# A change to a kernel

A Trainium2 kernel in raw Bass for eight cores. Each change is traced through the code before it is run; then its result is given, and at the end why.

## The inputs

From the reference program:

~~~python
kernel_name = 'mk_sandwich_d1_jaxref_1024_ff8ea4'
~~~

The reference program's inputs, by name, type and shape, before any split over the cores:

~~~text
L0_attn_x: float32 [2, 8192, 1024]
L0_attn_A_log: float32 [1024, 16]
L0_attn_W_B: float32 [16, 1024]
L0_attn_W_C: float32 [1024, 16]
L0_attn_D_skip: float32 [1024]
L0_attn_log_dt: float32 [1024]
L0_attn_W_in: float32 [2048, 1024]
L0_attn_b_in: float32 [2048]
L0_attn_W_out: float32 [1024, 1024]
L0_attn_b_out: float32 [1024]
L0_attn_ln_g: float32 [1024]
L0_attn_ln_b: float32 [1024]
L0_ffn_w1: float32 [4096, 1024]
L0_ffn_conv_w: float32 [4096, 1, 3]
L0_ffn_conv_b: float32 [4096]
L0_ffn_w2: float32 [1024, 4096]
~~~

## The kernel

This version passes the check below. Parts that the changes do not touch are left out, as marked.

~~~python
import numpy as np
import concourse.bass as bass
import concourse.mybir as mybir
from concourse.bass_utils import run_bass_kernel_spmd
F32 = mybir.dt.float32
BF16 = mybir.dt.bfloat16
F16 = mybir.dt.float16
F8 = mybir.dt.float8e4
I8 = mybir.dt.int8
AF = mybir.ActivationFunctionType
ALU = mybir.AluOpType
AXX = mybir.AxisListType.X
NB, L, D, S = 2, 8192, 1024, 16
DH = 4096
QPC = 4
TOWN = L // QPC
TLOC = TOWN + 2
KD = D // 128
# ... lines 19 to 30 left out
TC = 410
NTC = 5
NOWN = NTC
RUNS = [None] * NOWN + [(4 * i, 4 * i + 4) for i in range(12)]
NRUN = len(RUNS)
ROWT = TLOC + 127
# ... lines 37 to 48 left out
CHUNK_AT = {i + 1: v for i, v in RUN_AT.items() if v >= NOWN}
CHUNK_AT[0] = NOWN
STAT_AT = {i + 1: v for i, v in RUN_AT.items() if v < NOWN}
SEQ = [0, 1, 2, NOWN] + [RUN_AT[i] for i in sorted(RUN_AT)]
# ... lines 53 to 58 left out
BANK5 = [("stat", 1), ("stat", 2), ("chunk", NOWN)]
# ... lines 60 to 92 left out
class Signal:
# ... lines 94 to 98 left out
    def up(self, *key, by=1):
        self.n += by
        self.found[key] = self.n
        self.found["end"] = self.n
        return self.sem, by
    def dma(self, *key):
        return self.up(*key, by=16)
    def at(self, *key):
        return self.sem, self.known.get(key, 1)
    def last(self):
        return self.sem, self.n
    def end(self):
        return self.sem, self.known.get("end", 1)
# ... lines 112 to 115 left out
def write_program(known):
    nc = bass.Bass("TRN2", target_bir_lowering=False)
    signals = {}
    def sig(name):
        if name not in signals:
            signals[name] = Signal(nc, name, known)
        return signals[name]
    def DT(n, sh, dt=F32, kind="ExternalInput"):
        return nc.dram_tensor(n, sh, dt, kind=kind).ap()
    d_xo = DT("xo", [TLOC, D])
    d_xt = DT("xo_t", [128, KD * TLOC])
# ... lines 127 to 149 left out
    s_sz = nc.dram_tensor("s_sz", [D, TLOC], F32).ap()
    s_x2 = nc.dram_tensor("s_x2", [TLOC, D], F32).ap()
# ... lines 152 to 154 left out
    s_xm = nc.dram_tensor("s_xm", [S, TLOC], F32).ap()
# ... lines 156 to 170 left out
    def at(name, shape, dt_, size):
        addr = place[0]
        place[0] = (addr + size + 31) // 32 * 32
        return nc.alloc_sbuf_tensor_at(name, shape, dt_, offset=addr)
# ... lines 175 to 217 left out
    sb_xr = at("f_xr", [128, 2 * KD * 512], F32, 2 * KD * 512 * 4)
# ... lines 219 to 223 left out
    sb_xt = at("f_xt", [128, 2 * KD * TC], F32, 2 * KD * TC * 4)
    sb_ab = at("f_ab", [128, 4 * TC], F32, 4 * TC * 4)
    sb_mt = at("f_mt", [128, D], F32, D * 4)
    top = nc.sbuf_usable_end
    sb_o = over("f_o", [128, 3 * TC], F32, (top - 3 * TC * 4) // 32 * 32)
# ... lines 229 to 237 left out
    sb_xm32 = over("f_xm32", [80, TLOC], F32, zone4)
# ... lines 239 to 244 left out
    sb_xms = at("b_xms", [80, TLOC], BF16, TLOC * 2)
# ... lines 246 to 248 left out
    sb_y = at("b_y", [128, 3 * TC], F32, 3 * TC * 4)
    gst = (TC * 4 + 31) // 32 * 32
    gz_at = [gz_low, gz_low + gst] + [place[0] + i * gst for i in range(4)]
    place[0] = zone4 + 12288
    assert gz_at[-1] + TC * 4 <= place[0]
# ... lines 254 to 258 left out
    sb_gz = [over(f"b_gz{i}", [128, TC], F32, a) for i, a in enumerate(gz_at)]
    assert gz_at[-1] + TC * 4 <= top
# ... lines 261 to 301 left out
    psum = nc.alloc_psum_tensor("psum", [128, 4096], F32).ap()
# ... lines 303 to 309 left out
    VC = dict(ldt=0, gc=8, bc=16, binx=24, binz=32, dsk=40)
    def vc(name, i=0, n=1):
        return sb_vec.ap()[:, VC[name] + i:VC[name] + i + n]
    def wscale(i):
        return colw[:, 50 + i:51 + i]
    def capd(dram_ap, off, dims):
        return bass.AP(dram_ap.tensor, off, dims)
    def caps(h, off, dims):
        return bass.AP(h.ap().tensor, off, dims)
# ... lines 319 to 329 left out
    def c_over_s(h, width, off, n):
        return caps(h, off, [[width, 128], [0, S], [1, n]])
    def s_over_c(h, width, off, n):
        return caps(h, off, [[width, 128], [1, S], [0, n]])
    PIECES = ((0, 0, 0, 128), (1, 128, 0, 128), (2, 256, 0, 128), (3, 384, 102, 26))
    def run_x(v):
        if v < NOWN:
            h, o, w, step = ((sb_xt, 0, 2 * KD * TC, TC), (sb_xt, KD * TC, 2 * KD * TC, TC),
                             (sb_xu, 2 * TC, KD * XR // 2, XR // 2),
                             (sb_xt, 0, 2 * KD * TC, TC), (sb_xt, KD * TC, 2 * KD * TC, TC))[v]
            return h, o, w, TC, step
        return sb_xr, ((v + 1) % 2) * KD * 512, 2 * KD * 512, 512, 512
    def run_bank(v):
        return ps[3 + POS[v] % 2] if v else ps[0]
    def rawt_of(v):
# ... lines 345 to 350 stand in the diff
    DB_T, DB_V = sig("dskip_tensor"), sig("dskip_vector")
    ST_V = sig("stack_vector")
    NATLD = [sig(f"win_nat_loaded{k}") for k in range(KD)]
    SU_T, SU_V, SU_A, LATST = sig("setup_tensor"), sig("setup_vector"), sig("setup_scalar"), sig("logat_stored")
    XRLD = [sig("run_loaded0"), sig("run_loaded1")]
    RN_T, RN_V, RN_A = sig("run_tensor"), sig("run_vector"), sig("run_scalar")
    CH_T, Q_V = sig("chunk_tensor"), sig("q_vector")
    CO_V, CO_A = sig("cols_vector"), sig("cols_scalar")
    AB_T, AB_A = sig("abc_tensor"), sig("abc_scalar")
    XTLD, XN_V, XN_A = [sig(f"xt_loaded{k}") for k in range(NTC)], sig("norm_vector"), sig("norm_scalar")
    WRLD, WS_V, WS_A = [sig("wraw_loaded0"), sig("wraw_loaded1")], sig("wsplit_vector"), sig("wsplit_scalar")
    WR2LD = [sig(f"wraw2_loaded{k}") for k in range(3)]
    WM_V = sig("wscaled_vector")
    WI_T, WI_A, XZ = sig("win_tensor"), sig("win_scalar"), [sig(f"xz_stored{k}") for k in range(3)]
    LAB, P_A, G_T, G_V = [sig("logat_bc0"), sig("logat_bc1")], sig("p_scalar"), sig("g_tensor"), sig("g_vector")
    AM_T, AM_V, AMST, TOLD = sig("am_tensor"), sig("am_vector"), sig("am_stored"), sig("toep_loaded")
    Q_A, Q_T, XM_T, XM_V = sig("q_scalar"), sig("q_tensor"), sig("xmean_tensor"), sig("xmean_vector")
    XMST, XMLD, SH_T, SH_V = sig("xmean_stored"), sig("xmean_loaded"), sig("shift_tensor"), sig("shift_vector")
    BOLD, WO_V = sig("bout_loaded"), sig("bout_vector")
    GZLD, XNLD = [sig(f"gate_z_loaded{k}") for k in range(NGZ)], [sig("xown_loaded0"), sig("xown_loaded1")]
    GT_T, GT_V, GT_A = sig("gate_tensor"), sig("gate_vector"), sig("gate_scalar")
    LN_T, LN_V, LN_A, LN_G = sig("ln_tensor"), sig("ln_vector"), sig("ln_scalar"), sig("ln_gpsimd")
    X2ST, XQST = [sig("x2_stored0"), sig("x2_stored1")], [sig("xq_stored0"), sig("xq_stored1")]
    PKLD = [sig("wabs_loaded0"), sig("wabs_loaded1")]
    WQST = [sig("wq_stored0"), sig("wq_stored1")]
    W1LD = [sig(f"w1q_loaded{k}") for k in range(8)]
    WCKLD = [sig("wquant_loaded0"), sig("wquant_loaded1")]
    W1SLD = [sig("w1s_loaded0"), sig("w1s_loaded1")]
    W2LD = [sig(f"w2raw_loaded{k}") for k in range(4)]
    QW_G, F_G = sig("wquant_gpsimd"), sig("ffn1_gpsimd")
    QW_T, QW_V, QW_A = sig("wquant_tensor"), sig("wquant_vector"), sig("wquant_scalar")
    XQLD, X2LD = [sig("xq_loaded0"), sig("xq_loaded1")], [sig("x2res_loaded0"), sig("x2res_loaded1")]
    F_T, F_V, F_A = sig("ffn1_tensor"), sig("ffn1_vector"), sig("ffn1_scalar")
    K_T, K_V, K_A = sig("hquant_tensor"), sig("hquant_vector"), sig("hquant_scalar")
    H_T, H_V, H_A, H_G = sig("ffn2_tensor"), sig("ffn2_vector"), sig("ffn2_scalar"), sig("ffn2_gpsimd")
    OUT = [sig("out_stored0"), sig("out_stored1")]
    def sc(f, t, n=1):
        return sb_sc.ap()[:, f * NT + t:f * NT + t + n]
    RS4, NB4, NMU, AM, MX, KR, KK, RC = range(8)
    FB = 9 * NT
    def fcol(w, f, i=0, n=4):
        return sb_sc.ap()[:, FB + w * 24 + f * 4 + i:FB + w * 24 + f * 4 + i + n]
    def hcolumn(t, f, n=1):
        return sb_sc.ap()[:, FB + 120 + t * 4 + f:FB + 120 + t * 4 + f + n]
    statb = sb_sc.ap()[:, FB + 184:FB + 208]
    def tile_rows(t):
# ... lines 397 to 402 stand in the diff
    def ys(lo, k, c, n):
        o = k * XR + c
        return (xl if lo else xh)[:, o:o + n]
    def wz(lo, s, k):
        o = k * XR + s * 128
        return (xl if lo else xh)[:, o:o + 128]
    def y_slot(q):
        return sb_y.ap()[:, (q % 3) * TC:(q % 3) * TC + TC]
    def y_unit(lo, q):
        u, mo = divmod(q, KD)
        return ys(lo, mo, u * TC, TC)
    def item_bank(q):
        return ps[(4, 5, 7)[q % 3]][:, 0:TC]
    def wcc_of(c):
# ... lines 417 to 453 left out
    def hq_half(tt, half):
        h, o, row, width = HQ[tt % 4]
        return caps(h, o + half * 8 * row, [[width, 128], [row, 8], [1, 256]])
    def hq_of(tt, kh):
        h, o, row, width = HQ[tt % 4]
        return caps(h, o + (kh // 2) * row + (kh % 2) * 128, [[width, 128], [1, 128]])
    def w1_of(k, mh):
        o = (mh // 16 * 8 + k) * XROW + 2560 + (mh % 16) * 128
        return sb_w1q.ap()[:, o:o + 128]
    def w1s_of(k, g):
        o = (g // 4 % 2 * 8 + k) * 2048 + 1536 + (g % 4) * 128
        return sb_w1s.ap()[:, o:o + 128]
    def sync(e):
        for t, d in ((sb_vec, d_vec), (sb_la, d_alog)):
# ... lines 468 to 473 stand in the diff
        for j in range(2):
            s_wr(e, j)
        for t, d in ((sb_rev, d_rev), (sb_sh1, d_sh1), (sb_i01, d_i01), (sb_pcol, d_pcol), (sb_zc, d_zc), (sb_cw, d_cw),
                     (sb_hcol, d_hcol)):
            e.dma_start(out=t.ap(), in_=d).then_inc(*CONST.dma())
        e.dma_start(out=s_am[:, 0:128], in_=d_zpad).then_inc(*AMST.dma())
        e.wait_ge(*SU_V.at("lat"))
        for dc in range(KD):
            e.dma_start(out=capd(s_logat, dc * 128, [[D, S], [1, 128]]), in_=sb_lat.ap()[dc * 16:(dc + 1) * 16, :]
                        ).then_inc(*LATST.dma())
# ... lines 484 to 489 stand in the diff
                if LAST[j - 3] == i:
                    s_wr(e, j)
            e.wait_ge(*WI_A.at("out", i))
            e.dma_start(out=capd(s_sz, mi * 128 * TLOC + n * TC, [[TLOC, 128], [1, TC]]),
                        in_=sb_o.ap()[:, (i % 3) * TC:(i % 3) * TC + TC]).then_inc(*XZ[i % 3].dma(i))
            if i == AT_LAB or (i + 1 in AT_P and i + 1 > min(AT_P)):
                for s in AT_P[i + 1 if i != AT_LAB else min(AT_P)]:
                    if s == 0:
                        e.wait_ge(*LATST.end())
                        e.wait_ge(*XN_V.end())
                    elif s > 1:
                        e.wait_ge(*P_A.at(s - 2))
                    e.dma_start(out=sb_lab.ap()[:, (s % 2) * D:(s % 2) * D + D],
                                in_=capd(s_logat, s * D, [[1, 1], [0, 128], [1, D]])).then_inc(*LAB[s % 2].dma(s))
            if i == AT_AM:
                e.wait_ge(*AM_V.end())
                e.dma_start(out=s_am[:, 128:256], in_=sb_amt.ap()).then_inc(*AMST.dma())
                e.wait_ge(*AMST.end())
                e.dma_start(out=caps(sb_toep, 0, [[S * NQ, 128], [NQ, S], [1, NQ]]),
                            in_=capd(s_am, 0, [[1, 128], [256, S], [1, NQ]])).then_inc(*TOLD.dma())
            if i == AT_WCT:
                e.wait_ge(*XN_V.end())
                for g in range(3):
                    e.dma_start(out=sb_wc32.ap()[32 * g:32 * g + 16, :], in_=d_wct).then_inc(*WCTLD.dma())
            if i == AT_WSUM:
                e.wait_ge(*G_V.end())
                e.dma_start(out=sb_bo.ap(), in_=d_bout).then_inc(*BOLD.dma())
            if i == AT_TOEP:
                e.wait_ge(*XM_V.end())
                for g in range(4):
                    x = sb_xmt.ap()[32 * g:32 * g + 17, :]
                    src = bass.AP(x.tensor, x.offset + 1, [[4 * NQ, 16], [NQ, 4], [1, 128]])
                    e.dma_start(out=capd(s_xm, g * TLOC + 1, [[128, 16], [4 * TLOC, 4], [1, 128]]), in_=src
                                ).then_inc(*XMST.dma())
                x = sb_xmt.ap()
                for o, col in ((0, 0), (16 * 4 * NQ + 1, TOWN + 1)):
                    src = bass.AP(x.tensor, x.offset + o, [[32 * 4 * NQ, 4], [NQ, 4], [1, 1]])
                    e.dma_start(out=capd(s_xm, col, [[TLOC, 4], [4 * TLOC, 4], [1, 1]]), in_=src,
                                allow_slow_non_contiguous=True).then_inc(*XMST.dma())
                e.wait_ge(*XMST.end())
                for g in range(5):
                    e.dma_start(out=sb_xm32.ap()[16 * g:16 * g + 16, :], in_=s_xm).then_inc(*XMLD.dma())
# ... lines 532 to 536 left out
        for t in range(NT + 3):
            if 1 <= t <= NT:
                h = tile_rows(t - 1)
                e.wait_ge(*LN_A.at("x2", t - 1))
                e.dma_start(out=capd(s_x2, (t - 1) * 128 * D, [[D, h], [1, D]]),
                            in_=sb_y4.ap()[0:h, ((t - 1) % 2) * D:((t - 1) % 2) * D + D]).then_inc(*X2ST[(t - 1) % 2].dma(t - 1))
# ... lines 543 to 551 left out
            if t in (12, 14, 16, 17):
                e.wait_ge(*GT_T.at("mm", min(t - 1, 15) if t < 17 else 16))
                for j in ((t - 12) // 2 if t < 17 else 3, (t - 12) // 2 + 4 if t < 17 else 7):
                    e.dma_start(out=caps(sb_w1q, (j // 4) * 8 * XROW + 2560 + (j % 4) * 512, [[16 * XROW, 128], [XROW, KD], [1, 512]]),
                                in_=capd(s_wq, j * 512, [[NCK * 2048, 128], [DH, KD], [1, 512]])).then_inc(*W1LD[j].dma())
# ... lines 557 to 559 left out
        for t in range(16):
            if t > 1:
                e.wait_ge(*H_V.at("out", t - 2))
                e.dma_start(out=capd(d_out, (t - 2) * 128 * D, [[D, 128], [1, D]]),
                            in_=sb_x2t.ap()[:, (t % 2) * D:(t % 2) * D + D]).then_inc(*OUT[t % 2].dma(t - 2))
                e.wait_ge(*OUT[t % 2].last())
            e.dma_start(out=sb_x2t.ap()[:, (t % 2) * D:(t % 2) * D + D],
                        in_=capd(s_x2, (1 + t * 128) * D, [[D, 128], [1, D]])).then_inc(*X2LD[t % 2].dma(t))
            if t in (1, 5, 9):
                p = (t + 3) // 4
                e.wait_ge(*F_T.at("mm", p, KH - 1))
                if p == 1:
                    e.wait_ge(*XQST[0].at(6))
                    e.wait_ge(*LN_A.at("xq", 16))
                    e.dma_start(out=capd(s_xq, 6 * 128 * KD * WU + 128, [[KD * WU, 128], [WU, KD], [1, 2]]),
                                in_=caps(sb_xq16, 0, [[2 * KD, 128], [2, KD], [1, 2]])).then_inc(*XQST[1].dma(7))
                    e.wait_ge(*XQST[1].at(7))
                s_xqld(e, p + 1)
        for t in range(14, 16):
            e.wait_ge(*H_V.at("out", t))
            e.dma_start(out=capd(d_out, t * 128 * D, [[D, 128], [1, D]]),
                        in_=sb_x2t.ap()[:, (t % 2) * D:(t % 2) * D + D]).then_inc(*OUT[t % 2].dma(t))
        e.wait_ge(*OUT[0].end())
        e.wait_ge(*OUT[1].end())
# ... lines 584 to 589 stand in the diff
    def s_xt(e, n):
        h, o, w, _, step = run_x(n)
        e.dma_start(out=caps(h, o, [[w, 128], [step, KD], [1, TC]]),
                    in_=capd(d_xt, n * TC, [[KD * TLOC, 128], [TLOC, KD], [1, TC]])).then_inc(*XTLD[n].dma())
    def wr_slot(j):
        return j % 2 if j < 8 else (j - 8) % 3
    def wr_of(j):
        return sb_wr2.ap() if wr_slot(j) == 2 else sb_wr.ap()[:, wr_slot(j) * D:wr_slot(j) * D + D]
    def wr_loaded(j):
        return (WRLD if j < 8 else WR2LD)[wr_slot(j)].at(j)
    def s_wr(e, j):
        if j > 1:
            e.wait_ge(*WS_V.at(j - 2))
        e.dma_start(out=wr_of(j), in_=d_win[8 + j]).then_inc(*WRLD[j % 2].dma(j))
    def s_gz(e, q):
# ... lines 605 to 614 left out
        e.dma_start(out=sb_gz[q % NGZ].ap(), in_=capd(s_sz, mo * 128 * TLOC + u * TC, [[TLOC, 128], [1, TC]])
                    ).then_inc(*GZLD[q % NGZ].dma(q))
    def s_xown(e, t):
        h = tile_rows(t)
        e.dma_start(out=sb_xn.ap()[0:h, (t % 2) * D:(t % 2) * D + D],
                    in_=capd(d_xo, t * 128 * D, [[D, h], [1, D]])).then_inc(*XNLD[t % 2].dma(t))
    def s_xqst(e, v):
        e.wait_ge(*LN_A.at("xq", min(4 + 2 * v, 15)))
        e.dma_start(out=s_xq[v * 128:v * 128 + 128, :], in_=sb_xqs.ap()).then_inc(*XQST[v % 2].dma(v))
    def s_xqld(e, p):
        c, n = 0, width(p)
        while c < n:
            v, o = divmod(128 * FIRST[p] + 2 - 384 + c, WU)
            m = min(WU - o, n - c)
            e.dma_start(out=caps(sb_xq, c, [[KD * WX, 128], [WX, KD], [1, m]]),
                        in_=capd(s_xq, v * 128 * KD * WU + o, [[KD * WU, 128], [WU, KD], [1, m]])).then_inc(*XQLD[p % 2].dma(p))
            c += m
    def tensor(e):
        e.wait_ge(*VECLD.end())
        e.wait_ge(*SU_V.at("dt"))
        e.matmul(ps[7][:, 0:8], ones_bc, dt[:, 0:8], start=True, stop=True).then_inc(*SU_T.up("dtsum"))
        t_sums(e)
        e.wait_ge(*SELLD.end())
        e.wait_ge(*SU_A.at("ln"))
# ... lines 639 to 644 stand in the diff
                e.matmul(ps[3 + jh][32 * g:32 * g + 32, :], sb_wbt.ap()[:, ic * 32:ic * 32 + 32],
                         sb_nat.ap()[:, ic * D + jh * 512:ic * D + jh * 512 + 512], start=ic < 4, stop=ic > 3,
                         tile_position=(0, 32 * g)).then_inc(*SU_T.up("mt"))
        e.wait_ge(*B5_V.at("stat", 0))
        for jc in range(KD):
# ... lines 650 to 656 stand in the diff
            t_run(e, v)
            t_stat(e, v)
        t_run(e, NOWN)
        t_ab(e, 1)
        for i, (mi, n) in enumerate(GROUPS):
            e.wait_ge(*WS_V.at(mi))
            if mi == 0:
                e.wait_ge(*XN_V.at("lo", n, 1))
            if i > 2:
                e.wait_ge(*WI_A.at("out", i - 3))
            for pi in range(3):
                for k in range(KD):
                    e.matmul(ps[i % 3][:, 0:TC], wz(pi == 1, mi % 3, k), xs(pi == 2, k, n * TC, TC),
                             start=pi == 0 and k == 0, stop=pi == 2 and k == KD - 1).then_inc(*WI_T.up(i))
            if i in AB_AT:
                t_ab(e, AB_AT[i])
# ... lines 673 to 686 left out
            if i == AT_DBC:
                e.wait_ge(*RN_V.end())
                for k in range(KD):
                    e.matmul(ps[3 + k // 4][:, (k % 4) * 128:(k % 4) * 128 + 128], col_bc(vc("dsk", k)), ident,
# ... lines 691 to 756 left out
        for half in range(2):
# ... lines 758 to 788 left out
    def t_item(e, q):
        u, mo = divmod(q, KD)
        c = u * TC
# ... lines 792 to 799 left out
        for pi in range(3):
            w = wxl if pi == 1 else wxh
            for k in range(KD):
                e.matmul(out, w[:, mo * D + k * 128:mo * D + k * 128 + 128], xs(pi == 2, k, c, TC),
# ... lines 804 to 806 left out
        e.matmul(out, sb_wcs.ap()[:, mo * 128:(mo + 1) * 128], sb_xms.ap()[:, c:c + TC], start=False, stop=True
                 ).then_inc(*GT_T.up("item", q))
    def t_wout(e, t, half):
        h = tile_rows(t)
        out = ps[(t % 2) * 2 + half][0:h, :]
        if half == 0:
            e.wait_ge(*GT_V.at("lo", tile_item(t)))
# ... lines 814 to 828 left out
        return sb_first.ap()
    def bank5_free(*key):
        return B5_V.at(*BANK5[BANK5.index(key) - 1])
    def t_xsum(e, v, w, out, stop, key):
        h, o, width_, n, step = run_x(v)
        for k in range(KD):
            g = k % 4
            e.matmul(out[32 * g:32 * g + 32, 0:n], w[:, k * 32:k * 32 + 32],
                     caps(h, o + k * step, [[width_, 128], [1, n]]), start=k < 4, stop=stop and k > 3,
                     tile_position=(0, 32 * g)).then_inc(*RN_T.up(key, v))
    def t_sqsum(e, v):
        n = run_x(v)[3]
        for k in range(KD):
            g = k % 4
            e.wait_ge(*RN_A.at("sq", v, k // 4))
# ... lines 844 to 850 stand in the diff
        if v == 0:
            t_xsum(e, 0, sb_mgz.ap(), ps[2], True, "x")
            return
        if POS[v] > 2:
            e.wait_ge(*RN_V.at("rawt", SEQ[POS[v] - 2]))
        e.wait_ge(*run_loaded(v))
        t_xsum(e, v, mg, run_bank(v), False, "x")
        t_sqsum(e, v)
    def t_stat(e, n):
        e.wait_ge(*(RN_V.at("rawt", n) if n else RN_V.at("sums")))
        if n == 1:
            e.wait_ge(*SU_V.at("m"))
        elif n > 1:
            e.wait_ge(*bank5_free("stat", n))
        for i, c, j, m in PIECES:
            e.matmul(ps[5][:, 8 * n + 2 * i:8 * n + 2 * i + 2], rawt_of(n)[:, c - j:c - j + 128], sb_sel.ap()[:, 16:18],
                     start=True, stop=True).then_inc(*SC_T.up(n))
    def t_own(e):
        e.wait_ge(*RN_V.at("rawt", NOWN - 1))
# ... lines 870 to 878 left out
    def t_c12(e):
# ... lines 880 to 883 left out
        for jc in range(KD):
            e.matmul(ps[5][:, 416:432], col_bc(vc("bc", jc)), sb_m.ap()[:, jc * 16:jc * 16 + 16], start=jc == 0,
                     stop=False).then_inc(*SH_T.up())
        for ic in range(KD):
            e.matmul(ps[5][:, 416:432], col_bc(vc("binx", ic)), sb_wbt.ap()[:, ic * 32:ic * 32 + 16], start=False,
                     stop=ic == KD - 1).then_inc(*SH_T.up("c12"))
    def t_shift(e):
        e.wait_ge(*CO_V.at("past"))
        for f in range(2):
            for j, (mat, c0) in enumerate(((sb_sh1.ap(), CPAST), (col_first(), CPAST - 1))):
                e.matmul(ps[5][:, 310 + f * NT:310 + (f + 1) * NT], mat, cc((R1, TM)[f], c0, c0 + NT),
                         start=j == 0, stop=j == 1).then_inc(*SH_T.up("xc"))
    def t_chunks(e, v):
        c0, c1 = RUNS[v]
        e.wait_ge(*RN_V.at("rawt", v))
        e.wait_ge(*bank5_free("chunk", v))
        for j in range(c1 - c0):
            e.matmul(ps[5][:, j * RV:j * RV + RV], rawt_of(v)[:, j * 128:j * 128 + 128],
                     sb_sel.ap(), start=True, stop=True).then_inc(*CH_T.up(v))
    def t_ab(e, n):
        e.wait_ge(*SC_G.at(n))
        if n:
            e.wait_ge(*AB_A.at(n - 1))
        for f in range(2):
            for i, c, j, m in PIECES:
                o = f * 4 * NTC + n * 4 + i
                e.matmul(ps[6 + f][:, c:c + m], col_bc(sb_cab.ap()[:, o:o + 1]), ident[:, j:j + m],
                         start=True, stop=True).then_inc(*AB_T.up(n))
    def t_g(e, s):
        e.wait_ge(*P_A.at(s))
        if s == 0:
            e.wait_ge(*CO_V.at("u"))
            e.wait_ge(*AB_A.end())
        if s > 1:
            e.wait_ge(*G_V.at(s - 2))
        for dc in range(KD):
            e.matmul(ps[6 + s % 2][:, dc * 64:dc * 64 + 64], sb_p.ap()[:, (s % 2) * D + dc * 128:(s % 2) * D + dc * 128 + 128],
                     caps(sb_u, s * NC, [[S * NC, 128], [1, 64]]), start=True, stop=True).then_inc(*G_T.up(s))
# ... lines 922 to 944 left out
    def t_rbc(e, p):
        last = FIRST[p] + TILES[p]
        e.wait_ge(*LN_V.at("rc", last))
        if p == 0:
            e.wait_ge(*GT_V.at("lo", NITEM - 1))
# ... lines 950 to 962 left out
    def t_ffn1_tile(e, p, g):
# ... lines 964 to 969 left out
        if p == 0:
            if g == 0:
                e.wait_ge(*GT_V.at("lo", NITEM - 1))
# ... lines 973 to 992 left out
    def t_kbc(e, p):
        e.wait_ge(*K_V.at("k", p))
        for i in range(TILES[p]):
            e.matmul(kbanks(p)[1][:, i * 128:i * 128 + 128], col_bc(fcol(p, 2, i, 1)), ident, start=True, stop=True
                     ).then_inc(*K_T.up("bc", p))
# ... lines 998 to 1015 left out
    def vector(e):
        e.memset(sb_one.ap(), 1.0).then_inc(*SU_V.up())
        e.memset(sb_cst.ap()[:, 0:1], -MAGIC).then_inc(*SU_V.up())
        e.memset(sb_cst.ap()[:, 1:2], -0.5).then_inc(*SU_V.up())
        e.memset(mg, 0.0).then_inc(*SU_V.up())
        e.memset(sb_sq1.ap(), 0.0).then_inc(*SU_V.up())
        e.memset(sb_first.ap(), 0.0).then_inc(*SU_V.up())
        e.wait_ge(*SU_V.last())
        e.memset(sb_first.ap()[0:1, 0:1], 1.0).then_inc(*SU_V.up())
        e.memset(sb_sq1.ap()[:, 17:18], INV1024).then_inc(*SU_V.up())
        e.memset(caps(sb_mg, 16, [[KD * 32, 128], [32, KD]]), INV1024).then_inc(*SU_V.up())
        e.memset(sb_mgz.ap(), 0.0).then_inc(*SU_V.up("zero"))
        e.memset(sb_rowt.ap()[:, TLOC:ROWT], 0.0).then_inc(*SU_V.up("pad"))
        e.wait_ge(*VECLD.end())
        e.wait_ge(*SU_A.at("dt"))
        e.tensor_scalar(dt[:, 0:8], dt[:, 0:8], 1e-4, 1.0, op0=ALU.max, op1=ALU.min).then_inc(*SU_V.up("dt"))
        e.wait_ge(*SU_V.last())
        e.tensor_scalar(dt[:, 8:16], dt[:, 0:8], -1.0, None, op0=ALU.mult).then_inc(*SU_V.up())
        e.wait_ge(*SU_V.last())
        e.wait_ge(*SU_A.at("ea"))
        for dc in range(KD):
            sl = la[:, dc * 16:(dc + 1) * 16]
            e.tensor_scalar(sl, sl, dt[:, 8 + dc:9 + dc], None, op0=ALU.mult).then_inc(*SU_V.up("la"))
        e.wait_ge(*SU_A.at("abar"))
        e.tensor_scalar(la, la, 1e-8, 1.0 - 1e-8, op0=ALU.max, op1=ALU.min).then_inc(*SU_V.up("clip"))
        e.wait_ge(*SU_T.at("dtsum"))
        e.tensor_reduce(dt[:, 16:17], ps[7][:, 0:8], axis=AXX, op=ALU.add).then_inc(*SU_V.up())
        e.wait_ge(*SU_V.last())
        e.tensor_scalar(dt[:, 16:17], dt[:, 16:17], INV1024 * INV1024, None, op0=ALU.mult).then_inc(*SU_V.up())
        v_rawt(e, 0, "sums")
# ... lines 1046 to 1051 stand in the diff
        e.wait_ge(*SU_T.at("m"))
        e.wait_ge(*RN_T.at("ones", 0))
        for jc in range(KD):
            e.tensor_scalar(mg[:, jc * 32:jc * 32 + 16], ps[5][:, jc * RV:jc * RV + 16], dt[:, 16:17], vc("gc", jc),
                            op0=ALU.mult, op1=ALU.mult).then_inc(*SU_V.up())
        e.wait_ge(*SU_V.last())
        e.tensor_copy(caps(sb_mgz, 0, [[KD * 32, 128], [32, KD], [1, 16]]), caps(sb_mg, 0, [[KD * 32, 128], [32, KD], [1, 16]])
# ... lines 1059 to 1067 stand in the diff
        v_rawt(e, 2)
        v_normlo(e, 0, 1)
        v_stat(e, 2)
        v_wlo(e, 0)
        v_rawt(e, 0)
        v_rawt(e, NOWN)
        v_norm(e, 1, 0)
        v_wlo(e, 1)
        v_norm(e, 1, 1)
        v_wlo(e, 2)
        for hh in range(2):
            v_normlo(e, 1, hh)
        for i, (mi, n) in enumerate(GROUPS):
            if i in CHUNK_AT:
                v_chunks(e, CHUNK_AT[i])
            if i in RUN_AT:
                v_rawt(e, RUN_AT[i])
# ... lines 1085 to 1090 left out
            if i in NORM_AT:
                v_norm(e, *NORM_AT[i])
# ... lines 1093 to 1109 left out
            if i == AT_DBC:
                e.tensor_tensor(sb_dsb.ap(), vc("dsk", 0, KD), vc("binx", 0, KD), op=ALU.mult).then_inc(*DB_V.up())
# ... lines 1112 to 1283 left out
    def v_rawt(e, v, key="rawt"):
        n = run_x(v)[3]
        e.wait_ge(*(RN_T.at("x", 0) if v == 0 and key == "rawt" else RN_T.at("sq", v, 1)))
        if v == 0 and key == "rawt":
            e.wait_ge(*SC_T.at(0))
            e.wait_ge(*RN_V.at("sums"))
            e.tensor_tensor(rawt_of(0), ps[2][:, 0:n], rawt_of(0), op=ALU.add).then_inc(*RN_V.up("rawt", 0))
            return
        if v > NOWN:
            e.wait_ge(*CH_T.at(v - 1))
        e.tensor_copy(rawt_of(v), run_bank(v)[:, 0:n]).then_inc(*(RN_V.up("rawt", v) if key == "rawt" else RN_V.up(key)))
# ... lines 1295 to 1346 left out
    def v_wlo(e, j):
        e.wait_ge(*WS_A.at(j))
        e.tensor_tensor(split_of(j, 1), wr3(j), split_of(j, 0), op=ALU.subtract).then_inc(*WS_V.up(j))
    def wr3(j):
        return wr_of(j).rearrange("p (k m) -> p k m", k=KD)
    def split_of(j, part):
        if j < 8:
            return caps((sb_xh, sb_xl)[part], (j % 3) * 128, [[KD * XR, 128], [XR, KD], [1, 128]])
        h = ((sb_wxh, sb_wxl) if j < 16 else (sb_woh, sb_wol))[part]
        return caps(h, (j % 8) * D, [[KD * D, 128], [128, KD], [1, 128]])
    def x_of(n, k):
        h, o, w, _, step = run_x(n)
        return caps(h, o + k * step, [[w, 128], [1, TC]])
    def ab_of(n, f):
        return sb_ab.ap()[:, (n % 2) * 2 * TC + f * TC:(n % 2) * 2 * TC + f * TC + TC]
# ... lines 1362 to 1376 stand in the diff
        if s == 0:
            e.wait_ge(*G_V.at("zero"))
        e.tensor_copy(caps(sb_cf, (s % 2) * 512 + 1, [[1024, 128], [64, KD], [1, 63]]),
                      caps(sb_a128, s, [[128, 128], [16, KD], [0, 63]])).then_inc(*G_V.up())
        e.wait_ge(*G_V.last())
        e.wait_ge(*G_T.at(s))
        e.tensor_tensor_scan(sb_h.ap()[:, s * 512:s * 512 + 512], cf, ps[6 + s % 2], 0.0, op0=ALU.mult, op1=ALU.add
                             ).then_inc(*G_V.up(s))
    def pk_of(c):
        return sb_pk.ap()[:, (c % 2) * 2048:(c % 2) * 2048 + 2048]
    def wck_of(c):
        return sb_wck[c % 4].ap()
    def mv(which, t):
        return sb_mv.ap()[:, which * 40 + 2 * t:which * 40 + 2 * t + 2]
# ... lines 1391 to 1397 left out
    def v_gate(e, q):
        e.wait_ge(*GZLD[q % NGZ].at(q))
        if q > 2:
            e.wait_ge(*GT_V.at("lo", q - 3))
# ... lines 1402 to 1404 left out
    def v_gatelo(e, q):
        e.wait_ge(*GT_A.at("hi", q))
        e.tensor_tensor(y_unit(1, q), y_slot(q), y_unit(0, q), op=ALU.subtract).then_inc(*GT_V.up("lo", q))
# ... lines 1408 to 1472 left out
    def v_h8(e, t):
        p = PASS_OF[t]
        i = t - FIRST[p]
        e.wait_ge(*(K_T.at("bc", p) if p else K_A.at("kbc", 0)))
        if t > 1:
            e.wait_ge(*K_A.at("hq", t - 2, 1))
        for half in range(2):
# ... lines 1480 to 1497 left out
        for half in range(2):
# ... lines 1499 to 1503 left out
        b = 4 + (t % 2) * 2
        rs = hcolumn(t, 0)
        x = sb_x2t.ap()[:, (t % 2) * D:(t % 2) * D + D]
        e.wait_ge(*H_A.at("x", t))
        e.scalar_tensor_tensor(x, pair(b), rs, x, op0=ALU.mult, op1=ALU.add).then_inc(*H_V.up("stt", t))
        H_V.found[("out", t)] = H_V.n
    def scalar(e):
        e.wait_ge(*VECLD.end())
        e.activation(dt[:, 0:8], vc("ldt", 0, 8), AF.Exp).then_inc(*SU_A.up("dt"))
        e.activation(la, la, AF.Exp).then_inc(*SU_A.up("ea"))
        a_sq(e, 0)
        e.wait_ge(*SU_V.at("la"))
        e.activation(la, la, AF.Exp).then_inc(*SU_A.up("abar"))
        e.wait_ge(*SU_V.at("clip"))
# ... lines 1518 to 1526 stand in the diff
        a_sq(e, NOWN)
        a_ab(e, 1)
        a_whi(e, 1)
        a_xn(e, 1, 0)
        a_whi(e, 2)
        a_sq(e, RUN_AT[0])
        a_xn(e, 1, 1)
        for i, (mi, n) in enumerate(GROUPS):
            e.wait_ge(*WI_T.at(i))
            if i > 2:
                e.wait_ge(*XZ[i % 3].at(i - 3))
            e.activation(sb_o.ap()[:, (i % 3) * TC:(i % 3) * TC + TC], ps[i % 3][:, 0:TC], AF.Silu, bias=vc("binz", mi)
                         ).then_inc(*WI_A.up("out", i))
            for j in range(3, NZ):
                if LAST[j - 3] == i:
                    a_whi(e, j)
            if i in SQ_AT:
                a_sq(e, SQ_AT[i])
# ... lines 1545 to 1614 left out
    def a_wsign(e, c):
# ... lines 1616 to 1618 left out
        e.activation(sb_wq8.ap()[:, (c % 2) * 1024:(c % 2) * 1024 + 1024], wcc_of(c), AF.Sign,
                     bias=sb_cst.ap()[:, 0:1], saturate=False).then_inc(*QW_A.up("tern", c))
# ... lines 1621 to 1623 left out
    def a_ln(e, t):
# ... lines 1625 to 1629 left out
        e.activation(sb_cc.ap()[0:h, :], y, AF.Identity, bias=sc(NMU, t)[0:h, :]).then_inc(*LN_A.up("c", t))
    def a_ln2(e, t):
        h, b = tile_rows(t), (t % 2) * D
        y = sb_y4.ap()[0:h, b:b + D]
        e.wait_ge(*LN_A.at("c", t))
        e.activation(y, y, AF.Identity, bias=sc(NB4, t)[0:h, :]).then_inc(*LN_A.up("x2", t))
    def a_quant(e, t):
        h = tile_rows(t)
        e.wait_ge(*LN_V.at("k", t))
        if t > 2:
            e.wait_ge(*LN_T.at("xq", t - 3))
        e.activation(sb_q.ap()[0:h, (t % 3) * D:(t % 3) * D + D], sb_cc.ap()[0:h, :], AF.Copy, scale=sc(KK, t)[0:h, :],
                     bias=HALF16).then_inc(*LN_A.up("q", t))
    def a_wabs(e, wi, c, ck, col):
        e.activation(ck, ck, AF.Abs, accum_out=colw[:, col:col + 1]).then_inc(*QW_A.up("absc", wi, c))
# ... lines 1645 to 1652 stand in the diff
                         caps(h, o + half * 4 * step, [[w, 128], [step, 4], [1, n]]), AF.Square
                         ).then_inc(*RN_A.up("sq", v, half))
    def a_cols(e, c0, c1, key):
        e.wait_ge(*CO_V.at("i1", key))
        e.activation(cc(R1, c0, c1), cc(V1, c0, c1), AF.Sqrt).then_inc(*CO_A.up())
        e.wait_ge(*CO_V.at("i2", key))
        e.activation(cc(V2, c0, c1), cc(V2, c0, c1), AF.Sqrt).then_inc(*CO_A.up(key))
    def a_whi(e, j):
        e.wait_ge(*wr_loaded(j))
        if 2 < j < 8:
            e.wait_ge(*WI_T.at(LAST[j - 3]))
        elif 7 < j < 16:
            if j == 8:
                e.wait_ge(*G_T.end())
                e.wait_ge(*QW_V.at("absc", NCK - 1))
            e.wait_ge(*WM_V.at(j))
        elif j == 16:
            e.wait_ge(*Q_T.end())
        e.activation(split_of(j, 0), wr3(j), AF.Copy).then_inc(*WS_A.up(j))
    def a_ab(e, n):
        e.wait_ge(*AB_T.at(n))
        if n > 1:
            e.wait_ge(*XN_V.at("x", n - 2, 1))
        for f in range(2):
            e.activation(ab_of(n, f), ps[6 + f][:, 0:TC], AF.Copy).then_inc(*AB_A.up(n))
# ... lines 1678 to 1684 stand in the diff
    def a_xq(e, t):
        h = tile_rows(t)
        e.wait_ge(*LN_T.at("xq", t))
        src = bass.AP(psq.tensor, psq.offset, [[8192, 128], [128, KD], [1, h]])
        if t == 0:
            e.wait_ge(*GT_T.at("item", NITEM - 1))
        if t < 4:
            m = 128 if t < 3 else 2
            e.activation(caps(sb_xq, t * 128, [[KD * WX, 128], [WX, KD], [1, m]]),
                         bass.AP(psq.tensor, psq.offset, [[8192, 128], [128, KD], [1, m]]), AF.Copy, bias=-HALF16
                         ).then_inc(*LN_A.up("xq" if t < 3 else "xqd", t))
        if t > 3 and t % 2 and t < 16:
            e.wait_ge(*XQST[(t - 5) // 2 % 2].at((t - 5) // 2))
        if 2 < t < 16:
            e.activation(caps(sb_xqs, (t + 1) % 2 * 128, [[KD * WU, 128], [WU, KD], [1, h]]), src, AF.Copy, bias=-HALF16
                         ).then_inc(*LN_A.up("xq", t))
        if t == 16:
            e.activation(caps(sb_xq16, 0, [[2 * KD, 128], [2, KD], [1, h]]), src, AF.Copy, bias=-HALF16
# ... lines 1703 to 1719 left out
    def a_silu(e, p, g):
        e.wait_ge(*F_V.at("conv", p, g))
        e.activation(hs_of(p, g), hs_of(p, g), AF.Silu, bias=cwb[:, 96 + g:97 + g]).then_inc(*F_A.up("silu", p, g))
# ... lines 1723 to 1730 left out
    def a_ffn1(e, p):
        for g in range(KH + 1):
# ... lines 1733 to 1746 left out
            if p == 1 and g < KH:
# ... lines 1748 to 1750 left out
                e.activation(sb_w2q.ap()[:, g * 1024:g * 1024 + 1024], wck_of(g), AF.Sign, bias=sb_cst.ap()[:, 0:1],
                             saturate=False).then_inc(*QW_A.up("tern2", g))
        a_abs(e, p, KH - 1)
    def a_kbc(e):
        n = COLS[0]
        e.wait_ge(*K_T.at("bc", 0))
# ... lines 1757 to 1762 left out
            for half in range(2):
                a_hcast(e, FIRST[p] + i, half)
            if i == 1:
                a_ffn2(e, AT_EDGE[p])
    def a_hcast(e, t, half):
        if t > 3:
            e.wait_ge(*H_T.at("mm", t - 4, 1))
        elif t == 0:
            e.wait_ge(*GT_T.at("mm", 9))
        e.wait_ge(*K_V.at("hk", t, half))
        e.activation(hq_half(t, half), h8_rows(t, half, [[1, 256]]), AF.Copy).then_inc(*K_A.up("hq", t, half))
    def a_ffn2(e, t):
        x = sb_x2t.ap()[:, (t % 2) * D:(t % 2) * D + D]
        e.wait_ge(*H_G.at("nb", t))
# ... lines 1777 to 1792 stand in the diff
            if v == NOWN + 3:
                g_stat(e, 3)
            if v == NOWN + 5:
                g_stat(e, 4)
        for c in range(NCK):
            if c < 2:
                e.wait_ge(*RN_T.end())
            else:
                e.wait_ge(*QW_V.at("absc", c - 2))
            e.dma_start(out=pk_of(c), in_=d_w1[:, c * 2048:c * 2048 + 2048]).then_inc(*PKLD[c % 2].dma(c))
        for j in range(8, 24):
            if j < 10:
                e.wait_ge(*WS_V.at(7))
            elif j == 10:
# ... lines 1807 to 1809 left out
            e.dma_start(out=wr_of(j), in_=d_win[j - 8] if j < 16 else d_wout[:, (j - 16) * D:(j - 15) * D]
                        ).then_inc(*WR2LD[wr_slot(j)].dma(j))
# ... lines 1812 to 1869 left out
    def g_run(e, v):
        e.dma_start(out=caps(sb_xr, ((v + 1) % 2) * KD * 512, [[2 * KD * 512, 128], [512, KD], [1, 512]]),
                    in_=capd(d_xr, RUNS[v][0] * 128, [[KD * NC * 128, 128], [NC * 128, KD], [1, 512]])
                    ).then_inc(*XRLD[(v + 1) % 2].dma(v))
    def g_stat(e, n):
        def stat(i):
            return caps(sb_st, 8 * n + i, [[8 * NTC, 128], [2, 4]])
        var, r1, t, nm = (sb_stt.ap()[:, 4 * i:4 * i + 4] for i in range(4))
        ca, cb = (sb_cab.ap()[:, f * 4 * NTC + 4 * n:f * 4 * NTC + 4 * n + 4] for f in range(2))
        root = caps(sb_cst, 1, [[2, 128], [0, 4]])
        e.wait_ge(*B5_V.at("stat", n))
        if n:
            e.wait_ge(*SC_G.last())
        e.tensor_scalar(nm, stat(0), -1.0, None, op0=ALU.mult).then_inc(*SC_G.up())
        e.wait_ge(*SC_G.last())
        e.tensor_tensor(var, nm, nm, op=ALU.mult).then_inc(*SC_G.up())
        e.wait_ge(*SC_G.last())
        e.tensor_tensor(var, stat(1), var, op=ALU.subtract).then_inc(*SC_G.up())
        e.wait_ge(*SC_G.last())
        e.tensor_scalar(r1, var, EPS, None, op0=ALU.add).then_inc(*SC_G.up())
        e.wait_ge(*SC_G.last())
        e.tensor_tensor(r1, r1, root, op=ALU.pow).then_inc(*SC_G.up())
        e.wait_ge(*SC_G.last())
        e.tensor_tensor(t, var, r1, op=ALU.mult).then_inc(*SC_G.up())
        e.wait_ge(*SC_G.last())
        e.tensor_tensor(t, t, r1, op=ALU.mult).then_inc(*SC_G.up())
        e.wait_ge(*SC_G.last())
        e.tensor_scalar(t, t, EPS, None, op0=ALU.add).then_inc(*SC_G.up())
        e.wait_ge(*SC_G.last())
        e.tensor_tensor(t, t, root, op=ALU.pow).then_inc(*SC_G.up())
        e.wait_ge(*SC_G.last())
        e.tensor_tensor(ca, r1, t, op=ALU.mult).then_inc(*SC_G.up())
        e.wait_ge(*SC_G.last())
        e.tensor_tensor(cb, nm, ca, op=ALU.mult).then_inc(*SC_G.up(n))
# ... lines 1904 to 1940 left out
    def g_cast(e, c):
# ... lines 1942 to 1947 left out
        e.dma_start(out=wcc_of(c), in_=d_w1[:, c * 1024:c * 1024 + 1024]).then_inc(*WCKLD[c % 2].dma("cast", c))
# ... lines 1949 to 1952 left out
    def g_caststore(e, c):
        e.wait_ge(*QW_A.at("tern", c))
        e.dma_start(out=s_wq[:, c * 1024:c * 1024 + 1024],
                    in_=sb_wq8.ap()[:, (c % 2) * 1024:(c % 2) * 1024 + 1024]).then_inc(*WQST[c % 2].dma(c))
    def g_w2sum(e, c):
        if c > 1:
            e.wait_ge(*QW_A.at("absc", 2, c - 2))
        e.dma_start(out=wcc_of(c), in_=d_w2[:, c * 1024:c * 1024 + 1024]).then_inc(*WCKLD[c % 2].dma("sum", c))
    def g_w2(e, c):
        e.dma_start(out=wck_of(c), in_=d_w2[:, c * 1024:c * 1024 + 1024]).then_inc(*W2LD[c % 4].dma(c))
# ... lines 1963 to 1974 left out
def host_inputs(inputs):
# ... lines 1976 to 2009 left out
    for core in range(8):
        b, q = divmod(core, QPC)
        t0 = q * TOWN
        xo = np.zeros((TLOC, D), np.float32)
        lo = max(t0 - 1, 0)
        hi = min(t0 + TOWN + 1, L)
        xo[lo - (t0 - 1): lo - (t0 - 1) + (hi - lo)] = x[b, lo:hi]
# ... lines 2017 to 2036 left out
    for core in range(8):
# ... lines 2038 to 2040 left out
~~~

## The check

Each version is built for the chip and then run in the instruction-level simulator with its race detector on. The run must end, and the outputs must be finite and agree with the reference within bounds. A version can fail by a data race, a semaphore race, a deadlock, NaN or inf, wrong values, a read of memory that it has not written, or a refusal by the build. The simulator fills memory that was never written with NaN and refuses most reads of bytes that still belong to an earlier tile.

## Change 1, to the kernel above

~~~diff
--- before.py
+++ after.py
@@ -345,6 +345,7 @@
         return sb_rowt.ap()[:, v * TC:v * TC + TC] if v < NOWN else sb_rawp.ap()
     def run_loaded(v):
         return XTLD[v].end() if v < NOWN else XRLD[(v + 1) % 2].at(v)
+    X0LD = [sig("x0_loaded0"), sig("x0_loaded1")]
     CONST, WCTLD = sig("const_loaded"), sig("wct_loaded")
     VECLD, SELLD = sig("vecs_loaded"), sig("sel_loaded")
     SC_T, SC_G, B5_V = sig("stat_tensor"), sig("stat_gpsimd"), sig("bank5_vector")
@@ -397,6 +398,8 @@
         return 128 if t < 16 else 2
     def tile_item(t):
         return min((128 * t + 127) // TC, NTC - 1) * KD + KD - 1
+    def xn_of(n, k):
+        return caps(sb_xr, k * TC, [[2 * KD * 512, 128], [1, TC]]) if n == 0 else x_of(n, k)
     def xs(lo, k, c, n):
         o = k * XR + TC + c
         return (xl if lo else xh)[:, o:o + n]
@@ -468,6 +471,7 @@
             e.dma_start(out=t.ap(), in_=d).then_inc(*VECLD.dma())
         for t, d in ((sb_wbt, d_wbt), (sb_sel, d_sel), (sb_id, d_id)):
             e.dma_start(out=t.ap(), in_=d).then_inc(*SELLD.dma())
+        s_half(e, 1)
         for ic in range(5):
             s_nat(e, ic)
         s_xt(e, 1)
@@ -484,6 +488,8 @@
         s_wr(e, 2)
         for n in range(3, NTC):
             e.wait_ge(*XN_V.at("lo", n - 3, 1))
+            if n == 3:
+                e.wait_ge(*RN_T.at("x", 0))
             s_xt(e, n)
         for i, (mi, n) in enumerate(GROUPS):
             for j in range(3, NZ):
@@ -584,6 +590,9 @@
     def w1s_load(e, j):
         e.dma_start(out=caps(sb_w1s, (j % 2) * 8 * 2048 + 1536, [[16 * 2048, 128], [2048, KD], [1, 512]]),
                     in_=capd(s_wq, j * 512, [[NCK * 2048, 128], [DH, KD], [1, 512]])).then_inc(*W1SLD[j % 2].dma(j))
+    def s_half(e, half):
+        e.dma_start(out=caps(sb_xt, half * 4 * TC, [[2 * KD * TC, 128], [TC, 4], [1, TC]]),
+                    in_=capd(d_xt, half * 4 * TLOC, [[KD * TLOC, 128], [TLOC, 4], [1, TC]])).then_inc(*X0LD[half].dma())
     def s_nat(e, ic):
         e.dma_start(out=sb_nat.ap()[:, ic * D:(ic + 1) * D], in_=d_wnat[:, ic * D:(ic + 1) * D]
                     ).then_inc(*NATLD[ic].dma())
@@ -639,6 +648,8 @@
         e.transpose(ps[6][:, 0:128], la, ident).then_inc(*SU_T.up("la"))
         t_stat(e, 0)
         for ic in range(KD):
+            if ic == 4:
+                t_ab(e, 0)
             e.wait_ge(*NATLD[ic].end())
             g = ic % 4
             for jh in range(2):
@@ -650,7 +661,6 @@
             e.wait_ge(*SU_V.at("mt", jc // 4))
             e.matmul(ps[5][:, jc * RV:jc * RV + RV], sb_mt.ap()[:, jc * 128:jc * 128 + 128], sb_sel.ap(),
                      start=True, stop=True).then_inc(*SU_T.up("m"))
-        t_ab(e, 0)
         e.wait_ge(*SU_V.at("mg"))
         t_run(e, 0)
         for v in range(1, 3):
@@ -844,7 +854,8 @@
             e.matmul(run_bank(v)[32 * g:32 * g + 32, 0:n], sb_sq1.ap(), sb_sq.ap()[:, k * 512:k * 512 + n],
                      start=False, stop=k > 3, tile_position=(0, 32 * g)).then_inc(*RN_T.up("sq", v, k // 4))
     def t_sums(e):
-        e.wait_ge(*run_loaded(0))
+        for half in range(2):
+            e.wait_ge(*X0LD[half].end())
         t_xsum(e, 0, mg, ps[0], False, "ones")
         t_sqsum(e, 0)
     def t_run(e, v):
@@ -1046,6 +1057,9 @@
         v_stat(e, 0)
         e.wait_ge(*SU_T.at("la"))
         e.tensor_copy(sb_lat.ap(), ps[6][:, 0:128]).then_inc(*SU_V.up("lat"))
+        for half in range(2):
+            e.wait_ge(*X0LD[half].end())
+        v_norm(e, 0, 0)
         e.wait_ge(*SU_T.at("mt"))
         for jh in range(2):
             e.tensor_copy(sb_mt.ap()[:, jh * 512:jh * 512 + 512], ps[3 + jh]).then_inc(*SU_V.up("mt", jh))
@@ -1059,9 +1073,6 @@
                       ).then_inc(*SU_V.up("mg"))
         e.tensor_copy(caps(sb_m, 0, [[KD * 16, 128], [16, KD], [1, 16]]),
                       bass.AP(psum.tensor, 5 * 512, [[4096, 128], [RV, KD], [1, 16]])).then_inc(*SU_V.up("m"))
-        e.wait_ge(*RN_T.at("x", 0))
-        v_norm(e, 0, 0)
-        v_rawt(e, 1)
         v_norm(e, 0, 1)
         v_stat(e, 1)
         v_normlo(e, 0, 0)
@@ -1362,15 +1373,15 @@
     def v_norm(e, n, hh):
         e.wait_ge(*AB_A.at(n))
         for k in range(4 * hh, 4 * hh + 4):
-            x = x_of(n, k)
-            e.scalar_tensor_tensor(x, x, vc("gc", k), ab_of(n, 0), op0=ALU.mult, op1=ALU.mult).then_inc(*XN_V.up())
+            x = xn_of(n, k)
+            e.scalar_tensor_tensor(x, x_of(n, k), vc("gc", k), ab_of(n, 0), op0=ALU.mult, op1=ALU.mult).then_inc(*XN_V.up())
             e.wait_ge(*XN_V.last())
             e.scalar_tensor_tensor(x, ab_of(n, 1), vc("gc", k), x, op0=ALU.mult, op1=ALU.add).then_inc(*XN_V.up("xk", n, k))
         XN_V.found[("x", n, hh)] = XN_V.n
     def v_normlo(e, n, hh):
         for k in range(4 * hh, 4 * hh + 4):
             e.wait_ge(*XN_A.at(n, k))
-            e.scalar_tensor_tensor(xs(1, k, n * TC, TC), x_of(n, k), vc("bc", k), xs(0, k, n * TC, TC),
+            e.scalar_tensor_tensor(xs(1, k, n * TC, TC), xn_of(n, k), vc("bc", k), xs(0, k, n * TC, TC),
                                    op0=ALU.add, op1=ALU.subtract).then_inc(*XN_V.up("lo", n, hh))
     def v_scan(e, s):
         cf = sb_cf.ap()[:, (s % 2) * 512:(s % 2) * 512 + 512]
@@ -1518,9 +1529,9 @@
         e.activation(la, la, AF.Ln).then_inc(*SU_A.up("ln"))
         e.wait_ge(*SU_A.last())
         e.activation(a128, la, AF.Exp, scale=128.0).then_inc(*SU_A.up("a128"))
-        a_sq(e, 1)
         a_ab(e, 0)
         a_xn(e, 0, 0)
+        a_sq(e, 1)
         a_sq(e, 2)
         a_whi(e, 0)
         a_xn(e, 0, 1)
@@ -1645,8 +1656,11 @@
         QW_A.found[("abs", wi)] = QW_A.n
     def a_sq(e, v):
         h, o, w, n, step = run_x(v)
-        e.wait_ge(*run_loaded(v))
+        if v:
+            e.wait_ge(*run_loaded(v))
         for half in range(2):
+            if v == 0:
+                e.wait_ge(*X0LD[half].end())
             if v:
                 e.wait_ge(*RN_T.at("sq", SEQ[POS[v] - 1], half))
             e.activation(caps(sb_sq, half * 4 * 512, [[KD * 512, 128], [512, 4], [1, n]]),
@@ -1678,7 +1692,7 @@
     def a_xn(e, n, hh):
         for k in range(4 * hh, 4 * hh + 4):
             e.wait_ge(*XN_V.at("xk", n, k))
-            e.activation(xs(0, k, n * TC, TC), x_of(n, k), AF.Identity, bias=vc("bc", k)).then_inc(*XN_A.up(n, k))
+            e.activation(xs(0, k, n * TC, TC), xn_of(n, k), AF.Identity, bias=vc("bc", k)).then_inc(*XN_A.up(n, k))
     def a_gatehi(e, q):
         e.wait_ge(*GT_V.at("gate", q))
         e.activation(y_unit(0, q), y_slot(q), AF.Copy).then_inc(*GT_A.up("hi", q))
@@ -1777,16 +1791,17 @@
         e.wait_ge(*X2LD[t % 2].at(t))
         e.activation(x, x, AF.Identity, bias=hcolumn(t, 1)).then_inc(*H_A.up("x", t))
     def gpsimd(e):
-        s_xt(e, 0)
+        s_half(e, 0)
         for ic in range(5, KD):
             s_nat(e, ic)
         s_xt(e, 2)
         g_stat(e, 0)
-        e.wait_ge(*XTLD[2].end())
-        for v in range(NOWN, NOWN + 2):
-            g_run(e, v)
-        for n in range(1, 3):
-            g_stat(e, n)
+        e.wait_ge(*XTLD[1].end())
+        g_run(e, NOWN + 1)
+        g_stat(e, 1)
+        e.wait_ge(*XN_V.at("lo", 0, 1))
+        g_run(e, NOWN)
+        g_stat(e, 2)
         for v in range(NOWN + 2, NRUN):
             e.wait_ge(*RN_T.at("sq", v - 2, 1))
             g_run(e, v)
~~~

### Trace

1. Hunks in order.
   - `X0LD` adds two semaphores.
   - `xn_of` puts normalized window 0 in `sb_xr`, columns k*410.
   - sync gains `s_half(e, 1)`, and a wait on `RN_T.at("x", 0)` before `s_xt(e, 3)`.
   - `s_half` loads half of window 0 into `sb_xt`.
   - tensor moves `t_ab(e, 0)` (banks 6 and 7) from after the `sb_mt` loop to `ic == 4` of the setup loop.
   - `t_sums` and `a_sq(0)` wait on `X0LD`.
   - vector moves `v_norm(e, 0, 0)` before the `mt` copies and drops the `RN_T` "x" wait and `v_rawt(e, 1)`.
   - `v_norm`, `v_normlo` and `a_xn` use `xn_of`.
   - scalar moves `a_sq(e, 1)` after `a_xn(e, 0, 0)`.
   - gpsimd loads half 0, then orders `g_run(NOWN + 1)`, `g_stat(1)`, a wait on "lo", `g_run(NOWN)`, `g_stat(2)`.

2. Does the split load cover window 0? Half 0 writes columns 0 to 1639 (4*410) and half 1 columns 1640 to 3279, from rows k = 0..3 and 4..7 of `d_xt`. Each half has its own semaphore with one DMA of 16. `t_sums` waits for both, `a_sq(0)` waits for each half before squaring it, and vector waits for both before `v_norm`. Every reader of the raw window is covered.

3. Does `xn_of` collide with run loads in `sb_xr`? It uses columns 0 to 3279. `g_run(e, NOWN + 1)` has v = 6, slot (6+1)%2 = 1, columns 4096 to 8191, which is disjoint. `g_run(e, NOWN)` has v = 5, slot 0, columns 0 to 4095, which overlaps, but it waits on `XN_V.at("lo", 0, 1)`. That increment follows all `v_normlo(0, ·)`, each of which waited on `XN_A.at(n, k)`, so the scalar reads are done as well. Closed.

4. Is window 0 of `sb_xt` reused too early? `s_xt(e, 3)` writes offset 0. The raw readers are the square, `t_sums`, `v_norm` and `t_run(0)`. Waits on "lo" (0, 1) and on `RN_T.at("x", 0)` precede it, and the latter is the last window-0 matmul in `t_xsum(..., "x")`. Closed.

5. Does the new order deadlock? Vector in `v_norm(0, 0)` waits on `AB_A.at(0)`. Scalar `a_ab(0)` waits on `AB_T.at(0)`, the early `t_ab`, which waits on `SC_G.at(0)`. Gpsimd `g_stat(0)` waits on `B5_V.at("stat", 0)`, which comes from `v_stat(e, 0)`, earlier on vector. On tensor, ic 0 to 3 need only `NATLD` 0 to 3, loaded by sync. Scalar reaches `a_ab(0)` after "a128", whose inputs are earlier on vector. No cycle there. Later, gpsimd waits for "lo" (0, 1), which vector issues before `v_stat(e, 2)`, so `g_stat(2)` does not feed it.

6. Which waits did `t_ab(e, 0)` have at its old place? In the old code it followed `e.wait_ge(*SU_V.at("mt", jc // 4))`. On vector, "mt" is incremented after `e.tensor_copy(sb_lat.ap(), ps[6][:, 0:128]).then_inc(*SU_V.up("lat"))`, on the same counter `SU_V`. So the old `t_ab` started only after the copy out of bank 6 had counted. That ordering came only with the wait left behind.

7. What orders it now? Tensor runs `e.transpose(ps[6][:, 0:128], la, ident)`, then `t_stat(0)`, then ic 0 to 3 into banks 3 and 4 behind `NATLD`, then `t_ab(0)`. For n = 0 its only wait is `e.wait_ge(*SC_G.at(n))`; the `AB_A` wait is under `if n:`. Its f = 0, i = 0 matmul writes `ps[6][:, 0:128]`, precisely the columns `sb_lat` is copied from.

8. Does `SC_G.at(0)` imply the copy finished? `g_stat(0)` starts on `B5_V` "stat" 0, produced by `v_stat(e, 0)`. Vector issues `v_stat(e, 0)` before `e.wait_ge(*SU_T.at("la"))` and the copy. The body of `v_stat` is left out, but it precedes the copy and cannot carry its completion. Sync alone waits on `SU_V.at("lat")`, and nothing printed carries that to tensor. So the TensorE write of bank 6 and the VectorE read of it have no order. The gpsimd chain of eleven small operations makes an actual overlap unlikely in time, but that is not an ordering. The Trainium skill's PSUM page states that a TensorE write and a VectorE read on one bank and quadrant must be kept apart by semaphore, else the hardware raises a collision.

9. Is bank 7 exposed in the same way? The earlier reader is `e.tensor_reduce(dt[:, 16:17], ps[7][:, 0:8], ...)`, followed by `e.wait_ge(*SU_V.last())` before `v_stat(0)`. The chain through `B5_V` and `SC_G` covers it. Closed.

10. Who now writes `rawt_of(1)`? The removed `v_rawt(e, 1)` was the explicit call for window 1; the remaining vector calls printed are 0, 2, `NOWN` and those in `RUN_AT`. `SEQ` lists 1 separately from the `RUN_AT` values, and no hunk adds the call back. `t_stat(1)` waits on `RN_V.at("rawt", 1)`. With that key never recorded, `self.known.get(key, 1)` gives 1, already met by "sums". The matmuls then read `sb_rowt` columns 410 to 819, while the only other printed write outside the windows is the pad memset from `TLOC`. A second fault follows: the statistics of window 1 come from bytes this window never filled, which gives NaN or an unwritten read. It also lets `t_run(NOWN)` overwrite bank 4 unread. Whether those bytes were occupied earlier depends on lines left out.

11. Order of meeting: the bank 6 pair lies in the setup, at ic 4. The window 1 statistics come after `t_run(0)` and `t_run(1)`, well later on the same tensor queue, so the race should be flagged first. The missing `v_rawt(e, 1)` makes a pass very improbable even if the race goes unreported; then an unwritten read or NaN would be the outcome. The forecast is a data race on PSUM bank 6 between `t_ab(e, 0)` and the `sb_lat` copy.

Verdict before the run: it fails with a data race (chance of passing: 3 in 100).

### Result

The version failed with a data race.

~~~text
PsumBankConflict: PSUM bank conflict (core 0): PE WRITE(psum) and the earlier DVE READ(psum) both use PSUM bank 6, partitions 0-31, and nothing orders them: the earlier instruction is DVE instruction #27 and engine PE is only synchronized with DVE instructions through #26.
Prior Instruction I-7517 : DVE TensorCopy out=[dt.float32@f_lat_67_set:[[128, 128], [1, 128]]] in=[dt.float32@psum_set+3072:[[4096, 128], [1, 128]]]  update:S[setup_vector]++1
Current Instruction I-660 :  PE Matmult out=[dt.float32@psum_set+3072:[[4096, 128], [1, 128]]] in=[dt.float32@c_id_set:[[128, 128], [1, 128]], dt.float32@f_cab_49_set:[[40, 128], [0, 128]]] start_tensor_calc=True stop_tensor_calc=True tile_size=(128, 128) tile_position=(0, 0)  update:S[abc_tensor]++1
~~~

## Trying a fix

Steps 6 to 8: I-7517 is the `sb_lat` copy, DVE instruction #27, and I-660 is the early `t_ab(e, 0)` write, synchronized only through #26. Tensor needs the "lat" count there. Step 10's dropped `v_rawt(e, 1)` must also return, before `v_stat(e, 1)`.

~~~diff
--- before.py
+++ after.py
@@ -650,4 +650,5 @@
         for ic in range(KD):
             if ic == 4:
+                e.wait_ge(*SU_V.at("lat"))
                 t_ab(e, 0)
             e.wait_ge(*NATLD[ic].end())
@@ -1074,4 +1075,5 @@
         e.tensor_copy(caps(sb_m, 0, [[KD * 16, 128], [16, KD], [1, 16]]),
                       bass.AP(psum.tensor, 5 * 512, [[4096, 128], [RV, KD], [1, 16]])).then_inc(*SU_V.up("m"))
+        v_rawt(e, 1)
         v_norm(e, 0, 1)
         v_stat(e, 1)
~~~

The "lat" count orders the bank 6 read before the write, and its producers all precede ic 4 on tensor, so no cycle forms. Restored `v_rawt(e, 1)` waits for the squares of window 1, which scalar reaches after `v_norm(e, 0, 0)`, already issued. The remaining risk is the early `a_xn(e, 0, 0)`: its destination might share bytes with setup tensors whose placement is left out. Chance of passing: 81 in 100.

The patched version passed the check.

The pass confirms that the two added lines together leave no reported fault; each was not tested alone, and the patched version was not run on a chip. The wait cures the bank 6 race and keeps the early `t_ab(e, 0)`, which gives up only its overlap with the "lat" copy. The restored call again fills the row that the statistics of window 1 read; where it stands, `v_norm(e, 0, 1)` waits behind it for the squares of window 1. The try's worry about setup placement rested on left-out lines; the pass reports nothing there.

## Why change 1 failed

The deciding rule, from the Trainium skill's PSUM page: a TensorE write and a VectorE read of one bank and quadrant must be kept apart by semaphore, since the chip does not arbitrate and raises `PSUM_COLLISION`. Before the change, the "mt" wait gave that order. On a chip the Pool chain makes an overlap unlikely; not run. For the second fault: a wait on a key that is never recorded falls back to a count of 1, so it orders nothing after that counter's first increment, here "sums".

The trace in hindsight. Steps 6 to 8 decided it, and they hold; so does the count of eleven operations in `g_stat`. Step 8 left the body of `v_stat` unseen, and the message settles that doubt.

Step 10's second fault is real in the code: the change removed `v_rawt(e, 1)` and added it nowhere. The patched version restores the call. The predicted outcome, NaN or an unwritten read, was not run, and rested partly on left-out lines, as the step says.

To carry over. When a matmul block moves earlier on its queue, list the waits it used to stand behind, and check that one of those remaining still covers the last other-engine read or write of each PSUM bank it writes. When a group of lines is moved, check that every call in it reappears.
